# A change to a kernel

A Trainium2 kernel in raw Bass. Each change is traced through the code before it is run; then its result is given, and at the end why.

## The inputs

From the reference program:

~~~python
kernel_name = 'mk_gnn_preln_d4_gnn_r8_98f856'
~~~

The reference program's inputs, by name, type and shape:

~~~text
x: float32 [6250, 256]
src: int32 [100000]
dst: int32 [100000]
edge_type_11: int32 [100000]
L0_gnn_W_l: float32 [256, 256]
L0_gnn_W_r: float32 [256, 256]
L0_gnn_att: float32 [4, 64]
L0_gnn_bias: float32 [256]
L0_gnn_W1: float32 [256, 256]
L0_gnn_b1: float32 [256]
L0_gnn_W2: float32 [256, 256]
L0_gnn_b2: float32 [256]
L0_gnn_gamma1: float32 [256]
L0_gnn_beta1: float32 [256]
L0_gnn_gamma2: float32 [256]
L0_gnn_beta2: float32 [256]
L1_gnn_weight: float32 [256, 256]
L1_gnn_bias: float32 [256]
L1_gnn_alpha: float32 [11, 1]
L2_gnn_W1_msg: float32 [256, 256]
L2_gnn_b1_msg: float32 [256]
L2_gnn_W1_self: float32 [256, 256]
L2_gnn_b1_self: float32 [256]
L2_gnn_W2_msg: float32 [256, 256]
L2_gnn_b2_msg: float32 [256]
L2_gnn_W2_self: float32 [256, 256]
L2_gnn_b2_self: float32 [256]
L3_gnn_W_u: float32 [8, 256]
L3_gnn_b_u: float32 [8]
L3_gnn_W_v: float32 [8, 256]
~~~

## The kernel

This version passes the check below. Parts that the changes do not touch are left out, as marked.

~~~python
from contextlib import ExitStack
import numpy as np
import concourse.bass as bass
from concourse import mybir
F32 = mybir.dt.float32
I32 = mybir.dt.int32
BF16 = mybir.dt.bfloat16
ALU = mybir.AluOpType
ACT = mybir.ActivationFunctionType
AX = mybir.AxisListType
P = 128
N, D, E = (6250, 256, 100000)
NT = -(-N // P)
NP = NT * P
TAIL = N - (NT - 1) * P
ET = 784
EP = ET * P
PAIRS = ET // 2
NV = PAIRS + NT - 1
S = 2 * NV
# ... lines 21 to 25 left out
GS = 2 * VG
EG = 4
NEG = ET // EG
RG, RG0 = (6, 8)
EROWS = ET - (SB - 1) * P
HEADS0, HEADS3 = (4, 8)
WT = D + HEADS3
# ... lines 33 to 39 left out
assert NV % VG == 0 and ET % 8 == 0 and NT == GT * GT and (TAIL > 0) and EROWS > 0
# ... lines 41 to 45 left out
        self.val, self.c = (val, c)
class Turn:
    def __init__(self, val, c, total, inside):
        self.val, self.c, self.total, self.inside = val, c, total, inside
# ... lines 50 to 66 left out
def build(nc, t, out):
    with ExitStack() as top:
# ... lines 69 to 72 left out
        def sb(name, shape, dt=F32, ctx=top):
            return ctx.enter_context(nc.sbuf_tensor(own(name), shape, dt))
# ... lines 75 to 94 left out
        gidx = sb('gidx', [P, ET], I32)
        rel = sb('rel', [P, S])
        visits = sb('visits', [1, 5, VP], I32)
        node_of, pair_of, slot_of, group_of, slot0_of = (visits[0:1, k, :] for k in range(5))
        visits_by = sb('visits_by_group', [1, NEG], I32)
# ... lines 100 to 109 left out
        T0, T1, T2, T3 = (dram(f'table{i}', [NP, D]) for i in range(4))
        T4 = dram('table4', [NP, WT])
# ... lines 112 to 126 left out
        own_v, own_a, own_p = (sem(f's_own_{k}') for k in 'vap')
# ... lines 128 to 146 left out
        ring_free = [sem(f's_ring_free{b}') for b in range(RG0)]
# ... lines 148 to 150 left out
        def of_visits(eng, table, v0, regs, top):
            eng.load(regs, table[0:1, bass.ds(v0, len(regs))])
            return [eng.snap(r, min_val=0, max_val=top) for r in regs]
        def counts_of(eng, table, v0, raw, counts, base):
            eng.load(raw, table[0:1, bass.ds(v0, len(raw))])
# ... lines 156 to 162 left out
        def at_tile(view, v):
            return view[:, bass.ds(v, 1), :].rearrange('p a c -> p (a c)')
# ... lines 165 to 175 left out
        with ExitStack() as ctx:
            pss = [bank(f'ps_m{i}', ctx) for i in range(2)]
            keys_i = part(A, 0, [ET]).bitcast(I32)
# ... lines 179 to 181 left out
            ers = sb('edge_rows_i', [P, SB, 3 * P], I32, ctx)
            ere = part(A, 2000, [SB, 2 * P]).bitcast(I32)
# ... lines 184 to 190 left out
            step_i = part(A, 9200, [SB]).bitcast(I32)
            et_i = part(A, 9300, [SB]).bitcast(I32)
# ... lines 193 to 199 left out
            with phase() as block:
                @block.sync
                def _(sp):
# ... lines 203 to 205 left out
                    sp.dma_start(ere[0:EROWS, SB - 1, :], t['edge_tiles'][(SB - 1) * P:ET, 0:2 * P]).then_inc(s_meta, 16)
# ... lines 207 to 231 left out
                def _(g):
                    g.memset(ident[:, :], 0.0).then_inc(own_p, 1)
                    g.wait_ge(own_p, 1)
                    g.sem_inc(own_p, -1)
# ... lines 236 to 239 left out
                    g.affine_select(out=ident[:, :], in_=ident[:, :], compare_op=ALU.not_equal, fill=1.0, base=0, pattern=[[-1, P]], channel_multiplier=1).then_inc(own_p, 1)
                    g.wait_ge(own_p, 1)
                    g.sem_inc(own_p, -1)
# ... lines 243 to 245 left out
                    top_edge = g.to_reg(ET - 1)
# ... lines 247 to 251 left out
                def _(v):
# ... lines 253 to 307 left out
                    for c in range(SB):
                        n = min(P, ET - c * P)
                        v.wait_ge(tr_full[1], 1)
                        v.sem_inc(tr_full[1], -1)
                        v.tensor_copy(gidx[:, c * P:c * P + n], pss[1][:, 0:n])
# ... lines 313 to 317 left out
                    v.tensor_scalar(visits[0:1, 4, :], visits[0:1, 1, :], 2 * RG0 - 1, None, ALU.bitwise_and)
# ... lines 319 to 393 left out
        def ln_stats(view):
            with ExitStack() as ctx:
                st = sb('ln_parts', [P, NT, 6], F32, ctx)
                with phase() as block:
                    @block.vector
                    def _(v):
                        def stats(u):
                            v.bn_stats(st[:, bass.ds(u.val, 1), :].rearrange('p a c -> p (a c)'), at_tile(view, u.val))
# ... lines 402 to 606 left out
        def ln_pre(view, keep=None):
            def pre(a, u, hs):
                scale, bias = (rstd[:, bass.ds(u.val, 1)], nmr[:, bass.ds(u.val, 1)])
# ... lines 610 to 870 left out
                                v.wait_ge(res_free[b], 1)
                                v.sem_inc(res_free[b], -1)
                                if by_step:
                                    v.wait_ge(src_free[b], 1)
                                    v.sem_inc(src_free[b], -1)
                        @block.scalar
                        def _(a):
                            if beside:
                                beside(a)
                            for h in range(H):
                                a.wait_ge(ping, 1)
                                a.sem_inc(ping, -1)
                                x = a.activation(RL[:, h], RL[:, h], ACT.Exp)
                            x.then_inc(hot_full[0], 1)
        def one_hots(v, hot, u):
            shape = [P, GS, P]
            return v.tensor_tensor(hot, iota[:, :].unsqueeze(1).to_broadcast(shape), rel[:, bass.ds(u.val * GS, GS)].unsqueeze(2).to_broadcast(shape), ALU.is_equal)
        def weighted_one_hot(v, hot, s, wgt):
            return v.tensor_scalar(hot, iota[:, :], rel[:, bass.ds(s, 1)], wgt[:, bass.ds(s, 1)], ALU.is_equal, ALU.mult)
        def rows_count(name, n=2):
            return [Count(sem(f's_rows_{name}{b}')) for b in range(n)]
        def add_visits(v, u, regs, acc, ps, width, nbank):
            nt = of_visits(v, node_of, u.val * VG, regs, NT - 1)
            for j in range(VG):
                v.wait_ge(step_full, 1)
                v.sem_inc(step_full, -1)
                v.wait_ge(s_add.sem, u.val * VG + (j + nbank) + s_add.base)
                dst_ = at_tile(acc, nt[j])
                v.tensor_tensor(dst_, dst_, ps[(u.c * VG + j) % nbank][:, 0:width], ALU.add).then_inc(s_add.sem, 1)
        def zero_acc(v, acc_flat, nbank):
            v.memset(acc_flat, 0.0).then_inc(own_v, 1)
            v.wait_ge(own_v, 1)
            v.sem_inc(own_v, -1)
            s_add_start(v, nbank)
        def s_add_start(v, nbank):
            v.sem_inc(s_add.sem, nbank)
        def landed_groups(sp, s_rows, used, unused, ring, keep=None, kept=None):
            behind = ring // 2
            by_visit, done = (registers(sp, 'by_visit', 1), registers(sp, 'done', 1))
            def group(u):
                b = u.c % ring
                sp.wait_ge(s_rows[b].sem, (u.val - b) // ring * (16 * EG) + 16 * EG + s_rows[b].base)
                if keep:
                    keep(u, b)
                sp.sem_inc(s_landed.sem, 1)
            def release(u):
                b = u.c % ring
                counts_of(sp, visits_by[0:1, :], u.val, by_visit, done, used.base + unused)
                if kept:
                    kept(u, b)
                sp.wait_ge(used.sem, done[0])
                sp.sem_inc(ring_free[b], 1)
            for b in range(ring):
                sp.sem_inc(ring_free[b], 1)
            for t_ in turns(sp, NEG, ring, behind):
                if t_.has(0):
                    group(t_.at(0))
                if t_.has(behind):
                    release(t_.at(behind))
            for b in range(ring):
# ... lines 931 to 942 stand in the diff
                b = u.c % ring
                g.wait_ge(free[b], 1)
                g.sem_inc(free[b], -1)
# ... lines 946 to 951 stand in the diff
            NB = 4
            s_rows = rows_count(name, RG)
            with ExitStack() as ctx:
                G = sb('rows_in', [P, RG * EG, width], F32, ctx)
                idx = sb('gather_rows', [P, 2 * RG * EG], I32, ctx)
                hot = sb('hot', [P, 2, GS, P], F32, ctx)
                wgt = sb('step_weights', [P, S], F32, ctx) if weighted else None
                ps = [bank(f'ps_p{i}', ctx) for i in range(NB)]
                if fold:
                    parts = part(fold[1], 0, [2, CHAINS + 1, D])
                    total = part(fold[1], 2 * (CHAINS + 1) * D, [D])
                if own:
                    W = sb('own_weights', [P, 2, D], F32, ctx)
                    ownb = sb('own_bias', [P, D], F32, ctx)
                    h_tile = sb('own_tile', [P, D], F32, ctx)
                    hT = sb('own_T', [P, 2, P], F32, ctx)
                    psH = bank('ps_own_T', ctx)
                    psW = bank('ps_own', ctx)
                def beside(u):
                    return u.c % 2 == 0 and (not isinstance(u.val, int) or u.val // 2 < NT)
                with phase() as block:
                    @block.sync
                    def _(sp):
                        if weighted:
                            load(sp, wgt[:, :], wgt_d)
                        if fold:
                            for b in (0, 1):
                                load(sp, parts[:, b, CHAINS, :], bcast_row(fold[0]))
                        if own:
                            load(sp, W[:, :, :], kchunks(t[own[1]]))
                            load(sp, ownb[:, :], bcast_row(t[own[2]]))
                        if weighted or fold or own:
                            loaded(sp)
                            sp.sem_inc(aux_full[0], 1)
                            sp.sem_inc(aux_full[1], 1)
                        landed_groups(sp, s_rows, s_add, NB, RG)
                    @block.scalar
                    def _(a):
                        def sums_in(u):
                            b = u.c // 2 % 2
                            if beside(u):
                                a.wait_ge(src_free[b], 1)
                                a.sem_inc(src_free[b], -1)
                                a.dma_start(parts[:, b, 0:CHAINS, :], scat.rearrange('(k n) c -> n k c', k=CHAINS)[bass.ds(u.val * (P // 2), P), :, :]).then_inc(s_load[b].sem, 16)
                        def own_fill(u):
                            if beside(u):
                                a.activation(h_tile[:, :], at_tile(own[0], u.val // 2), ACT.Copy).then_inc(mid_full[0], 1)
                        def own_copyT(u):
                            if beside(u):
                                a.wait_ge(tr_full[0], 1)
                                a.sem_inc(tr_full[0], -1)
                                a.activation(hT[:, :, :].rearrange('p k n -> p (k n)'), psH[:, 0:2 * P], ACT.Copy).then_inc(lhs_full[0], 1)
                        if own:
                            for t_ in turns(a, NU, 2, 1, steady=2 * (NT - 1)):
                                if t_.has(0):
                                    own_fill(t_.at(0))
                                if t_.has(1):
                                    own_copyT(t_.at(1))
                        if fold:
                            for t_ in turns(a, 2 * NT, 4, 0):
                                sums_in(t_.at(0))
                    @block.gpsimd
                    def _(g):
                        gather(g, table, lambda k: G[:, k, 0:D], s_rows, RG, EG, ring_free, idx, 2)
                    @block.tensor
                    def _(te):
                        slots, groups, landed = (registers(te, f'{r}_{name}', VG) for r in ('slot', 'group', 'landed'))
                        def multiply(u):
# ... lines 1020 to 1024 left out
                            for j in range(VG):
                                te.wait_ge(s_landed.sem, landed[j])
                                te.wait_ge(s_add.sem, u.val * VG + (j + 1) + s_add.base)
                                for k in (0, 1):
                                    x = te.matmul(ps[(u.c * VG + j) % NB][:, 0:width], hot[:, b, 2 * j + k, :], at_tile(G, slot[j] * 2 + k), start=k == 0, stop=k == 1)
# ... lines 1030 to 1058 left out
                    def _(v):
                        regs = registers(v, f'nt_{name}', VG)
                        if width > D:
                            v.memset(G[:, :, D:width], 1.0).then_inc(own_v, 1)
# ... lines 1063 to 1071 left out
                        def hots(u):
                            b = u.c % 2
                            if weighted:
                                for j in range(GS):
                                    x = weighted_one_hot(v, hot[:, b, j, :], u.val * GS + j, wgt)
# ... lines 1077 to 1085 left out
                                v.tensor_tensor(at_tile(own[0], u.val // 2), psW[:, 0:D], ownb[:, :], ALU.add)
                        def fold_sum(u):
                            b = u.c // 2 % 2
                            if beside(u):
                                v.wait_ge(s_load[b].sem, u.val // 4 * 16 + 16 + s_load[b].base)
                                v.tensor_reduce(total, parts[:, b].rearrange('p k c -> p c k'), AX.X, ALU.add).then_inc(own_v, 1)
                        def fold_add(u):
                            if beside(u):
                                v.wait_ge(own_v, 1)
                                v.sem_inc(own_v, -1)
                                v.sem_inc(src_free[u.c // 2 % 2], 1)
                                v.wait_ge(s_add.sem, u.val * VG + NB + s_add.base)
                                x = at_tile(acc, u.val // 2)
                                v.tensor_tensor(x, x, total, ALU.add).then_inc(own_v, 1)
                                v.wait_ge(own_v, 1)
                                v.sem_inc(own_v, -1)
                        if fold:
                            for b in (0, 1):
                                v.sem_inc(src_free[b], 1)
                            for t_ in turns(v, NU, 4, 1, steady=2 * (NT - 1)):
                                if t_.has(0):
                                    hots(t_.at(0))
                                if t_.has(0):
                                    fold_sum(t_.at(0))
                                if t_.has(1):
                                    adds(t_.at(1))
                                if t_.has(0):
                                    fold_add(t_.at(0))
                            for b in (0, 1):
                                v.wait_ge(src_free[b], 1)
                                v.sem_inc(src_free[b], -1)
                        elif own:
                            for t_ in turns(v, NU, 2, 1, steady=2 * (NT - 1)):
                                if t_.has(0):
                                    hots(t_.at(0))
                                if t_.has(1):
                                    adds(t_.at(1))
                                if t_.has(1):
                                    own_out(t_.at(1))
                        else:
                            for t_ in turns(v, NU, 2, 1):
                                if t_.has(0):
                                    hots(t_.at(0))
                                if t_.has(1):
                                    adds(t_.at(1))
            s_add.base += NV + NB
            s_landed.base += NEG
            for b in range(RG):
                s_rows[b].base += 16 * EG * len(range(b, NEG, RG))
            if fold:
                for b in (0, 1):
                    s_load[b].base += 16 * len(range(b, NT, 2))
        def attention_fetch0(LG, attc, room):
            G = part(room, 0, [RG0 * EG, D])
            rows_by = part(room, RG0 * EG * D, [2, GS * P // 2]).bitcast(BF16)
            spread = part(room, RG0 * EG * D + GS * P, [2, GS * P])
            s_rows = rows_count('att0_', RG0)
            s_keep = [Count(sem(f's_keep{b}')) for b in range(RG0)]
            s_row_in = [sem(f's_row_in{b}') for b in (0, 1)]
            row_free = [sem(f's_row_free{b}') for b in (0, 1)]
            with ExitStack() as ctx:
                feat = sb('feat', [P, 2, 2 * D], F32, ctx)
                idx = sb('gather_rows', [P, RG0 * EG], I32, ctx)
                featT = sb('featT', [P, 2, 4, P], F32, ctx)
                psX = [bank(f'psX{b}', ctx) for b in (0, 1)]
                psF = [bank(f'psF{b}', ctx) for b in (0, 1)]
                psL = [bank(f'psL{b}', ctx) for b in (0, 1)]
                with phase() as block:
                    @block.sync
                    def _(sp):
                        sp.wait_ge(ping, 1)
                        sp.sem_inc(ping, -1)
                        for h in range(HEADS0):
                            load(sp, attc[h % 2 * 64:h % 2 * 64 + 64, h // 2, h:h + 1], t['L0_gnn_att'][h:h + 1, :].rearrange('a c -> c a'), allow_slow_non_contiguous=True)
                        loaded(sp)
                        sp.sem_inc(pong, 1)
                        def keep(u, b):
                            sp.dma_start(Eb[bass.ds(u.val * 2, 2), :, :].rearrange('a p c -> p a c'), G[:, b * EG:(b + 1) * EG, :].rearrange('p (a k) c -> p a (k c)', k=2)).then_inc(s_keep[b].sem, 16)
                        def kept(u, b):
                            sp.wait_ge(s_keep[b].sem, (u.val - b) // RG0 * 16 + 16 + s_keep[b].base)
                        landed_groups(sp, s_rows, s_used, 0, RG0, keep, kept)
                    @block.gpsimd
                    def _(g):
                        gather(g, T0, lambda k: G[:, k, :], s_rows, RG0, EG, ring_free, idx, 1)
                    @block.scalar
                    def _(a):
                        def rows_in(u):
                            if u.c % VG:
                                return
                            b = u.c // VG % 2
                            a.wait_ge(row_free[b], 1)
                            a.sem_inc(row_free[b], -1)
                            a.dma_start(rows_by[:, b, :], rrow_d[bass.ds(u.val * 2, GS), :].rearrange('(a q) e -> a (q e)', a=1).partition_broadcast(P).rearrange('p a e -> p (a e)')).then_inc(s_row_in[b], 16)
                        def copyF(u):
                            b = u.c % 2
                            a.wait_ge(mid_full[b], 1)
                            a.sem_inc(mid_full[b], -1)
                            a.activation(featT[:, b].rearrange('p k n -> p (k n)'), psF[b][:, :], ACT.Copy).then_inc(act_full[b], 1)
                        for t_ in turns(a, NV, 2 * VG, 9):
                            if t_.has(0):
                                rows_in(t_.at(0))
                            if t_.has(9):
                                copyF(t_.at(9))
                    @block.tensor
                    def _(te):
                        regs = registers(te, 'nt_att0', VG)
                        def fetch_xr(u):
                            b, ub = (u.c % 2, u.c // VG % 2)
                            if u.c % VG == 0:
                                te.wait_ge(hot_ready[ub], 1)
                                te.sem_inc(hot_ready[ub], -1)
                            nt = te.snap(regs[u.c % VG], min_val=0, max_val=NT - 1)
                            for k in (0, 1):
                                at = (u.c % VG * 2 + k) * P
                                x = te.matmul(psX[b][:, k * D:(k + 1) * D], spread[:, ub, at:at + P], at_tile(A256, nt), start=True, stop=True)
                            x.then_inc(res_full[b], 1)
                        def load_nt(u):
                            if u.c % VG == 0:
                                te.load(regs, node_of[0:1, bass.ds(u.val, VG)])
                        def transF(u):
                            b = u.c % 2
                            te.wait_ge(src_full[b], 1)
                            te.sem_inc(src_full[b], -1)
                            for k in range(4):
                                x = te.transpose(psF[b][:, k * P:(k + 1) * P], feat[:, b, k * P:(k + 1) * P], ident[:, :])
                            x.then_inc(mid_full[b], 1)
                        def logit(u):
                            b, gb = (u.c % 2, u.c // VG % 2)
                            te.wait_ge(act_full[b], 1)
                            te.sem_inc(act_full[b], -1)
                            if u.c % VG == 0:
                                te.wait_ge(aux_free[gb], 1)
                                te.sem_inc(aux_free[gb], -1)
                            for k in (0, 1):
                                col = (u.c % VG * 2 + k) * HEADS0
                                for c in (0, 1):
                                    x = te.matmul(psL[gb][:, col:col + HEADS0], featT[:, b, 2 * k + c, :], attc[:, c, :], start=c == 0, stop=c == 1)
                            if u.c % VG == VG - 1:
                                x.then_inc(aux_full[gb], 1)
                        te.wait_ge(pong, 1)
                        te.sem_inc(pong, -1)
                        for t_ in turns(te, NV, 2 * VG, 6):
                            if t_.has(6):
                                logit(t_.at(6))
                            if t_.has(4):
                                transF(t_.at(4))
                            if t_.has(2):
# ... lines 1233 to 1236 left out
                    def _(v):
# ... lines 1238 to 1259 left out
                        def feats(u):
                            b = u.c % 2
                            if u.c % VG == 0:
                                v.load(slots, slot0_of[0:1, bass.ds(u.val, VG)])
                                counts_of(v, group_of, u.val, groups, landed, s_landed.base)
                            slot = v.snap(slots[u.c % VG], min_val=0, max_val=2 * RG0 - 1)
# ... lines 1266 to 1268 left out
                            v.tensor_tensor(feat[:, b, :], G[:, bass.ds(slot * 2, 2), :].rearrange('p a c -> p (a c)'), psX[b][:, :], ALU.add).then_inc(own_v, 1)
# ... lines 1270 to 1275 left out
                        def logits_out(u):
# ... lines 1277 to 1281 left out
                            v.tensor_copy(LG[:, bass.ds((u.val - (VG - 1)) * 2, GS), :], psL[gb][:, 0:GS * HEADS0].rearrange('p (s h) -> p s h', h=HEADS0)).then_inc(aux_free[gb], 1)
# ... lines 1283 to 1299 left out
        def attention_sum(name, LG, heads, head_major, extras, acc, acc_flat, room):
# ... lines 1301 to 1304 left out
            Gs = part(room, LB * GS * D, [2 * GS, width])
            hot = part(room, LB * GS * D + 2 * GS * width, [2, GS, P])
            s_back_in = [sem(f's_back_in_{name}{b}') for b in range(LB)]
            back_free = [sem(f's_back_free_{name}{b}') for b in range(LB)]
            with ExitStack() as ctx:
                ps = [bank(f'ps_p{i}', ctx) for i in range(NB)]
                with phase() as block:
                    @block.sync
                    def _(sp):
                        pairs = registers(sp, f'pair_in_{name}', VG)
                        def back(u):
# ... lines 1316 to 1319 left out
                            for j in range(VG):
                                sp.dma_start(GL[:, b, j, :], Eb[bass.ds(pair[j], 1), :, :].rearrange('a p c -> p (a c)')).then_inc(s_back_in[b], 16)
# ... lines 1322 to 1324 left out
                    def _(a):
                        pairs = registers(a, f'pair_more_{name}', VG)
                        def more(u):
# ... lines 1328 to 1331 left out
                            for j in range(VG):
                                at = D
                                for table, k in [(LG, heads)] + extras:
                                    x = a.activation(Gs[:, b * GS + 2 * j:b * GS + 2 * j + 2, at:at + k], table[:, bass.ds(pair[j] * 2, 2), :], ACT.Copy)
# ... lines 1336 to 1340 left out
                    def _(te):
                        def multiply(u):
# ... lines 1343 to 1347 left out
                            for j in range(VG):
# ... lines 1349 to 1353 left out
                                for k in (0, 1):
                                    x = te.matmul(ps[(u.c * VG + j) % NB][:, 0:width], hot[:, b, 2 * j + k, :], Gs[:, b * GS + 2 * j + k, :], start=k == 0, stop=k == 1)
# ... lines 1356 to 1359 left out
                    def _(v):
# ... lines 1361 to 1367 left out
                        def scale(u):
# ... lines 1369 to 1373 left out
                            for j in range(VG):
                                w = LG[:, bass.ds(pair[j] * 2, 2), :]
                                out_ = Gs[:, b * GS + 2 * j:b * GS + 2 * j + 2, 0:D]
# ... lines 1377 to 1400 left out
        def grp(view, u, n=GT):
            return view[:, bass.ds(u.val * n, n), :]
        def column_norm(Y, gamma, beta, finish, scale_, gb, beside=None):
            with ExitStack() as ctx:
# ... lines 1405 to 1409 left out
                with phase() as block:
# ... lines 1411 to 1419 left out
                    def _(g):
                        g.memset(ones[:, 0, :], 1.0).then_inc(own_p, 1)
                        g.wait_ge(own_p, 1)
                        g.sem_inc(own_p, -1)
                        g.affine_select(out=ones[:, 1, :], in_=ones[:, 0, :], compare_op=ALU.is_ge, fill=0.0, base=TAIL - 1, pattern=[[0, P]], channel_multiplier=-1).then_inc(own_p, 1)
                        g.wait_ge(own_p, 1)
                        g.sem_inc(own_p, -1)
                        g.sem_inc(hot_full[0], 1)
                    def sums(te, rhs_of, ps, before=None):
                        def one(u):
                            if before:
                                before(u)
                            last_ = isinstance(u.val, int) and u.val == NT - 1
                            x = te.matmul(ps[:, 0:D], ones[:, 1 if last_ else 0, :], rhs_of(u), start=isinstance(u.val, int) and u.val == 0, stop=last_)
# ... lines 1434 to 1436 left out
                    def _(te):
# ... lines 1438 to 1444 left out
                        def square_group(u):
# ... lines 1446 to 1448 left out
                            for j in range(GT):
                                first = u.c == 0 and isinstance(u.val, int) and (u.val == 0) and (j == 0)
                                last_ = isinstance(u.val, int) and u.val == GT - 1 and (j == GT - 1)
# ... lines 1452 to 1523 left out
        def scatter_pass(SUP, room, table):
            Q = 4
            NQ = S // Q
            RB = 4
# ... lines 1528 to 1537 left out
            with ExitStack() as ctx:
# ... lines 1539 to 1542 left out
                idx = sb('idx', [P, RB, Q], I32, ctx)
# ... lines 1544 to 1547 left out
                with phase() as block:
                    @block.sync
                    def _(sp):
# ... lines 1551 to 1557 left out
                        def rows_in(u):
# ... lines 1559 to 1561 left out
                            sp.dma_start(srow[:, b * Q:(b + 1) * Q, :].rearrange('p q e -> p (q e)'), srcrow_d[bass.ds(u.val * Q, Q), :].rearrange('(a q) e -> a (q e)', a=1).partition_broadcast(P).rearrange('p a e -> p (a e)')).then_inc(s_load[b].sem, 16)
# ... lines 1563 to 1566 left out
                    def _(g):
                        g.memset(lower, 1.0).then_inc(own_p, 1)
                        g.wait_ge(own_p, 1)
                        g.sem_inc(own_p, -1)
                        g.iota(dump_row[:, :], [[0, 1]], base=NP, channel_multiplier=1, allow_small_or_imprecise_dtypes=True)
                        g.iota(start[:, :], [[ND, CHAINS]], base=0, channel_multiplier=0, allow_small_or_imprecise_dtypes=True)
                        g.affine_select(out=lower, in_=lower, compare_op=ALU.is_gt, fill=0.0, base=0, pattern=[[-1, P]], channel_multiplier=1).then_inc(own_p, 1)
                        g.wait_ge(own_p, 1)
                        g.sem_inc(own_p, -1)
# ... lines 1576 to 1579 left out
                        def scatter(u):
# ... lines 1581 to 1585 left out
                            for j in range(Q):
                                k = half * Q + j
                                if not isinstance(u.val, int) or u.val >= 2:
                                    g.wait_ge(s_scat[k].sem, (u.val - half) * (16 // 2) + s_scat[k].base)
                                g.reg_add(bound, nought, CHAINS * ND - 1)
                                g.indirect_dma_start(out=scat, out_offset=bass.IndirectOffsetOnAxis(ap=idx[:, b, j:j + 1], axis=0), in_=sums[:, b, j, :], in_offset=None, bounds_check=bound, oob_is_err=True, compute_op=ALU.add).then_inc(s_scat[k].sem, 16)
                        def landed(u):
                            b, half = (u.c % RB, u.c % 2)
                            if isinstance(u.val, int) and u.val >= NQ - 2:
# ... lines 1595 to 1665 left out
                                if j % 2 == 0:
                                    te.wait_ge(res_free[j // 2], 1)
                                    te.sem_inc(res_free[j // 2], -1)
                                x = te.matmul(psO[2 * b + j // 2][:, j % 2 * D:(j % 2 + 1) * D], pairs[:, b * Q + j, :], at_tile(SUP, nt[j // 2]), start=True, stop=True)
                                if j % 2:
                                    x.then_inc(res_full[j // 2], 1)
                        for t_ in turns(te, NQ, 2, 1):
                            if t_.has(0):
                                pairmm(t_.at(0))
                            if t_.has(1):
                                summm(t_.at(1))
                    @block.vector
                    def _(v):
                        v.wait_ge(aux_full[0], 1)
                        v.sem_inc(aux_full[0], -1)
                        v.wait_ge(aux_full[1], 1)
                        v.sem_inc(aux_full[1], -1)
                        v.tensor_tensor(row.rearrange('p (n k) -> p n k', k=CHAINS), source.rearrange('p (n k) -> p n k', k=CHAINS), start[:, :].unsqueeze(1).to_broadcast([P, S // CHAINS, CHAINS]), ALU.add)
                        v.tensor_scalar(away, source, -1.0, dump_row[:, 0:1], ALU.mult, ALU.add).then_inc(own_v, 1)
                        v.wait_ge(own_v, 1)
                        v.sem_inc(own_v, -1)
                        def marks(u):
                            b, rb = (u.c % 2, u.c % RB)
                            v.wait_ge(hot_free[b], 1)
                            v.sem_inc(hot_free[b], -1)
                            src = [source[:, bass.ds(u.val * Q + j, 1)] for j in range(Q)]
                            steps = bass.ds(u.val * Q, Q)
                            for j in range(Q):
                                weighted_one_hot(v, hot[:, b * Q + j, :], u.val * Q + j, wgt)
                            v.wait_ge(s_load[b].sem, (u.val - b) * (16 // 2) + 16 + s_load[b].base)
                            for j in range(Q):
                                x = v.scalar_tensor_tensor(out=marked[:, j, :], in0=srow[:, b * Q + j, :], scalar=src[j], in1=lower, op0=ALU.is_equal, op1=ALU.mult, accum_out=earlier[:, b, j:j + 1])
                            x.then_inc(own_v, 1)
                            for j in range(Q):
                                x = v.tensor_scalar(same[:, b * Q + j, :], srow[:, b * Q + j, :], src[j], None, ALU.is_equal)
                            x.then_inc(hot_full[b], 1)
                            v.wait_ge(own_v, 1)
                            v.sem_inc(own_v, -1)
                            v.scalar_tensor_tensor(out=earlier[:, b, :], in0=earlier[:, b, :], scalar=0.0, in1=away[:, steps], op0=ALU.is_gt, op1=ALU.mult).then_inc(own_v, 1)
                            v.wait_ge(own_v, 1)
                            v.sem_inc(own_v, -1)
                            v.wait_ge(slot_kept[rb], 1)
                            v.sem_inc(slot_kept[rb], -1)
                            v.tensor_tensor(idx[:, rb, :], earlier[:, b, :], row[:, steps], ALU.add).then_inc(idx_full[rb], 1)
                        for t_ in turns(v, NQ, RB, 0):
                            marks(t_.at(0))
            for b in (0, 1):
                s_load[b].base += 16 * NQ // 2
        def attention_fetch3(LG, SV, rows_room, T_room):
            R3 = 6
            NG3 = ET // GS
            AHEAD = 13
            G = part(rows_room, 0, [R3 * GS, WT])
            rows_by = part(T_room, 0, [2, GS * P // 2]).bitcast(BF16)
            spread = part(T_room, 2 * GS * P, [2, GS * P])
            s_rows = rows_count('att3_', R3)
            s_row_in = [sem(f's_row_in3{b}') for b in (0, 1)]
            row_free = [sem(f's_row_free3{b}') for b in (0, 1)]
            kept3 = [Count(sem(f's_kept3{b}')) for b in range(R3)]
            free3 = [sem(f's_slot_free3{b}') for b in range(R3)]
            read3 = [sem(f's_slot_read3{b}') for b in range(R3)]
            with ExitStack() as ctx:
                psS = [bank(f'psS{b}', ctx) for b in (0, 1)]
                idx = sb('gather_rows', [P, R3 * GS], I32, ctx)
                with phase() as block:
                    @block.sync
                    def _(sp):
                        def keep(u):
                            b = u.c % R3
                            sp.wait_ge(s_rows[b].sem, (u.val - b) // R3 * (16 * GS) + 16 * GS + s_rows[b].base)
                            for j in range(VG):
                                sp.dma_start(Eb[bass.ds(u.val * VG + j, 1), :, :].rearrange('a p (s c) -> p (a s) c', c=D), G[:, b * GS + 2 * j:b * GS + 2 * j + 2, 0:D]).then_inc(kept3[b].sem, 16)
                        def release(u):
                            b = u.c % R3
                            sp.wait_ge(kept3[b].sem, (u.val - b) // R3 * (16 * VG) + 16 * VG + kept3[b].base)
                            sp.wait_ge(read3[b], 1)
                            sp.sem_inc(read3[b], -1)
                            sp.sem_inc(free3[b], 1)
                        for b in range(R3):
                            sp.sem_inc(free3[b], 1)
                        behind = R3 // 2
                        for t_ in turns(sp, NG3, R3, behind):
                            if t_.has(0):
                                keep(t_.at(0))
                            if t_.has(behind):
                                release(t_.at(behind))
                        for b in range(R3):
                            sp.wait_ge(free3[b], 1)
                            sp.sem_inc(free3[b], -1)
                    @block.gpsimd
                    def _(g):
                        gather(g, T4, lambda k: G[:, k, :], s_rows, R3, GS, free3, idx, 1)
                    @block.scalar
                    def _(a):
                        def rows_in(u):
                            b = u.c % 2
                            a.wait_ge(row_free[b], 1)
                            a.sem_inc(row_free[b], -1)
                            a.dma_start(rows_by[:, b, :], rrow_d[bass.ds(u.val * GS, GS), :].rearrange('(a q) e -> a (q e)', a=1).partition_broadcast(P).rearrange('p a e -> p (a e)')).then_inc(s_row_in[b], 16)
                        for t_ in turns(a, NU, 2, 0):
                            rows_in(t_.at(0))
                    @block.tensor
                    def _(te):
                        regs = registers(te, 'nt_att3', VG)
                        def scores(u):
                            b = u.c % 2
                            nt = of_visits(te, node_of, u.val * VG, regs, NT - 1)
                            te.wait_ge(hot_full[b], 1)
                            te.sem_inc(hot_full[b], -1)
                            te.wait_ge(res_free[b], 1)
                            te.sem_inc(res_free[b], -1)
                            for j in range(GS):
                                x = te.matmul(psS[b][:, j * HEADS3:(j + 1) * HEADS3], spread[:, b, j * P:(j + 1) * P], at_tile(SV, nt[j // 2]), start=True, stop=True)
                            x.then_inc(res_full[b], 1)
                        for t_ in turns(te, NU, 2, 0):
                            scores(t_.at(0))
                    @block.vector
                    def _(v):
                        pairs = registers(v, 'pair_att3', VG)
                        v.memset(LG[:, :, :], 0.0).then_inc(own_v, 1)
                        v.wait_ge(own_v, 1)
                        v.sem_inc(own_v, -1)
                        for b in (0, 1):
                            v.sem_inc(res_free[b], 1)
                            v.sem_inc(row_free[b], 1)
                        def hots(u):
                            b = u.c % 2
                            v.wait_ge(s_row_in[b], 16)
                            v.sem_inc(s_row_in[b], -16)
                            v.tensor_scalar(spread[:, b, :], rows_by[:, b, :], lane_no[:, 0:1], None, ALU.is_equal).then_inc(hot_full[b], 1)
                        def scores_in(u):
                            b = u.c % 2
                            pair = of_visits(v, pair_of, u.val * VG, pairs, PAIRS - 1)
                            v.wait_ge(res_full[b], 1)
                            v.sem_inc(res_full[b], -1)
                            v.sem_inc(row_free[b], 1)
                            for j in range(VG):
                                x = LG[:, bass.ds(pair[j] * 2, 2), :]
                                v.tensor_tensor(x, x, psS[b][:, 2 * j * HEADS3:2 * (j + 1) * HEADS3].rearrange('p (s h) -> p s h', h=HEADS3), ALU.add).then_inc(own_v, 1)
                                v.wait_ge(own_v, 1)
                                v.sem_inc(own_v, -1)
                            v.sem_inc(res_free[b], 1)
                        def logits(u):
                            gb = u.c % R3
                            x = LG[:, bass.ds(u.val * GS, GS), :]
                            v.wait_ge(s_rows[gb].sem, (u.val - gb) // R3 * (16 * GS) + 16 * GS + s_rows[gb].base)
                            v.tensor_tensor(x, x, G[:, gb * GS:(gb + 1) * GS, D:WT], ALU.add).then_inc(own_v, 1)
                            v.wait_ge(own_v, 1)
                            v.sem_inc(own_v, -1)
                            v.sem_inc(read3[gb], 1)
                            v.scalar_tensor_tensor(out=x, in0=x, scalar=0.2, in1=x, op0=ALU.mult, op1=ALU.max)
                        for n in range(AHEAD + 1):
                            hots(U(n, n))
                            if n:
                                scores_in(U(n - 1, n - 1))
                        first = AHEAD + 1
                        steady = (NU - first) // R3 * R3
                        with v.Fori(0, steady // R3) as i:
                            for k in range(R3):
                                hots(U(i * R3 + (first + k), first + k))
                                scores_in(U(i * R3 + (first + k - 1), first + k - 1))
                                logits(U(i * R3 + k, k))
# ... lines 1828 to 1850 left out
        with ExitStack() as ctx:
# ... lines 1852 to 1876 left out
            dense_loop(1, 2 * D, w0, ln_pre(B256, H0), post0, nrows=2, save=[(T0, XL)], beside=lambda a: zero_sums(a, range(0, 3)), self_stages=(self_leak, self_sum, self_logit), gpsimd=self_weigh)
        with ExitStack() as L0:
# ... lines 1879 to 1887 left out
            with ExitStack() as ctx:
                xl = part(A, 0, [GT, D])
                sm = [sb(f'small{k}', [P, GT, HEADS0], F32, ctx) for k in range(4)]
                with phase() as block:
                    @block.sync
                    def _(sp):
                        def group(u):
                            sp.wait_ge(src_free[0], 1)
                            sp.sem_inc(src_free[0], -1)
                            sp.dma_start(xl[:, :, :], T0[bass.ds(u.val * (GT * P), GT * P), :].rearrange('(t p) c -> p t c', p=P)).then_inc(s_load[0].sem, 16)
# ... lines 1898 to 1912 left out
                    def _(v):
                        v.sem_inc(src_free[0], 1)
                        def join(u):
                            acc = ACCB[:, bass.ds(u.val * GT, GT), :]
                            wsum, peak, hit = (acc[:, :, D:D + 4], acc[:, :, D + 4:D + 8], acc[:, :, D + 8:D + 9])
                            e, s_, x2, x3 = (k[:, :, :] for k in sm)
                            sl = SL[:, bass.ds(u.val * GT, GT), :]
# ... lines 1920 to 2009 left out
        def add_residual(v, u, y):
            x = grp(B256, u)
            if isinstance(u.val, int) and u.val == 0:
# ... lines 2013 to 2029 left out
        with phase() as block:
            @block.scalar
            def _(a):
                def norm(u):
                    x = a.activation(at_tile(A256, u.val), at_tile(B256, u.val), ACT.Relu, bias=nmr[:, bass.ds(u.val, 1)], scale=rstd[:, bass.ds(u.val, 1)])
# ... lines 2035 to 2054 left out
        def sums_pre(acc):
            def pre(a, u, hs):
                return a.activation(hs[:, 0, :], acc[:, bass.ds(u.val, 1), 0:D].rearrange('p a c -> p (a c)'), ACT.Copy)
            return pre
        def post_conv1(v, u, ps, rows):
            y = at_tile(A256, u.val)
            dg = ACC1[:, bass.ds(u.val, 1), D:D + 1].rearrange('p a c -> p (a c)')
            v.tensor_copy(deg[:, bass.ds(u.val, 1)], dg)
# ... lines 2063 to 2071 left out
        def post_conv2(v, u, ps, rows):
# ... lines 2073 to 2076 left out
            v.scalar_tensor_tensor(out=x, in0=rows[:, 0, :], scalar=deg[:, bass.ds(u.val, 1)], in1=x, op0=ALU.mult, op1=ALU.add).then_inc(own_v, 1)
# ... lines 2078 to 2083 left out
        with ExitStack() as L3:
# ... lines 2085 to 2089 left out
            def pre_uv(a, u, hs):
                scale, bias = (rstd[:, bass.ds(u.val, 1)], nmr[:, bass.ds(u.val, 1)])
                a.activation(H4[:, bass.ds(u.val, 1), 0:D].rearrange('p a c -> p (a c)'), at_tile(B256, u.val), ACT.Relu, bias=bias, scale=scale)
                return a.activation(hs[:, 0, :], at_tile(B256, u.val), ACT.Relu, bias=bias, scale=scale)
            def post_uv(v, u, ps, rows):
                v.tensor_tensor(H4[:, bass.ds(u.val, 1), D:WT].rearrange('p a c -> p (a c)'), ps[:, 0:HEADS3], rows[:, 0, 0:HEADS3], ALU.add)
                return v.tensor_copy(at_tile(SV, u.val), ps[:, HEADS3:2 * HEADS3])
            dense_loop(1, 2 * HEADS3, w_uv, pre_uv, post_uv, nrows=1, save=[(T4, H4)])
# ... lines 2098 to 2101 left out
            with ExitStack() as ctx:
                rd = sb('denominators', [P, GT, HEADS3], F32, ctx)
                with phase() as block:
                    @block.vector
                    def _(v):
                        def final(u):
                            acc = ACC3[:, bass.ds(u.val * GT, GT), :]
# ... lines 2109 to 2142 left out
def kernel(**inputs):
# ... lines 2144 to 2154 left out
    dst = np.pad(np.asarray(inputs["dst"]), (0, pad), constant_values=N).reshape(ET, P)
    src = np.pad(np.asarray(inputs["src"]), (0, pad)).reshape(ET, P)
    typ = np.pad(np.asarray(inputs["edge_type_11"]), (0, pad), constant_values=RELS).reshape(ET, P)
# ... lines 2158 to 2164 left out
~~~

## The check

Each version is built for the chip and then run in the instruction-level simulator with its race detector on. The run must end, and the outputs must be finite and agree with the reference within bounds. A version can fail by a data race, a semaphore race, a deadlock, NaN or inf, wrong values, a read of memory that it has not written, or a refusal by the build. The simulator fills memory that was never written with NaN and refuses most reads of bytes that still belong to an earlier tile.

## Change 1, to the kernel above

~~~diff
--- before.py
+++ after.py
@@ -931,12 +931,15 @@
                 sp.wait_ge(ring_free[b], 1)
                 sp.sem_inc(ring_free[b], -1)
         def index_columns(g, u, ring, per, idx, together):
-            b, at = (u.c % (together * ring), u.c % together)
-            if at == 0:
-                n = together * per if not isinstance(u.val, int) else min(together * per, ET - u.val * per)
-                g.tensor_copy(idx[:, b * per:b * per + n], gidx[:, bass.ds(u.val * per, n)]).then_inc(own_p, 1)
+            b = u.c % (together * ring)
+            def copy(val, at):
+                n = together * per if not isinstance(val, int) else min(together * per, ET - val * per)
+                if not isinstance(val, int) or n > 0:
+                    g.tensor_copy(idx[:, at * per:at * per + n], gidx[:, bass.ds(val * per, n)]).then_inc(own_p, 1)
+            if u.c % together == 0:
                 g.wait_ge(own_p, 1)
                 g.sem_inc(own_p, -1)
+                copy(u.val + together, (b + together) % (together * ring))
             return [idx[:, b * per + j:b * per + j + 1] for j in range(per)]
         def gather(g, table, rows_of, s_rows, ring, per, free, idx, together):
             def fetch(u):
@@ -946,6 +949,7 @@
                 rows = index_columns(g, u, ring, per, idx, together)
                 for j in range(per):
                     g.indirect_dma_start(out=rows_of(b * per + j), out_offset=None, in_=table, in_offset=bass.IndirectOffsetOnAxis(ap=rows[j], axis=0)).then_inc(s_rows[b].sem, 16)
+            g.tensor_copy(idx[:, 0:together * per], gidx[:, 0:together * per]).then_inc(own_p, 1)
             for t_ in turns(g, ET // per, together * ring, 0):
                 fetch(t_.at(0))
         def plain_pass(name, table, acc, acc_flat, width, weighted, fold=None, own=None):
~~~

### Trace

1. Hunks in order.
   - `index_columns`: the Pool copy from `gidx` to `idx` now serves the visit `u.val + together`, into columns from `((b + together) % (together * ring)) * per`. The `own_p` wait moves ahead of the copy, and a copy with `n` of 0 is skipped when the visit is a Python integer.
   - `gather`: one copy of the first `together * per` columns into `idx[:, 0:together * per]` is added before the turns, with an `own_p` increment.
   - No shape changes. `idx` has 2*6*4 = 48 columns in `plain_pass`, 8*4 = 32 in `attention_fetch0` and 6*GS in `attention_fetch3`.

2. Does `own_p` stay balanced? The prologue raises it to 1. Turn 0 waits for 1, takes it to 0, and its copy raises it to 1 again; each later turn with `u.c % together == 0` does the same.
   - With `together` = 1, ring 8, 784/4 = 196 turns, turn 195 asks for visit 196: n = min(4, 784-784) = 0, so there is no copy and no increment.
   - With `together` = 2, turn 192 copies visits 194 and 195 (n = min(8, 784-776) = 8), and turn 194 asks for 196, so n = 0.
   - 196 leaves a remainder of 4 by both 8 and 12. `turns` itself is left out, so whether those last visits come as integers is not printed. On the natural split the semaphore ends at 0. Each wait has one pending increment, so no semaphore fault appears here.

3. Are indices written before the gather reads them? Turn 0 in `attention_fetch0` uses columns 0:4, written by the prologue and waited for through `own_p`. Turn 1 uses columns 4:8, written at turn 0 and waited for at turn 1. With `together` = 2, turn 1 uses columns 4:8 of the prologue's 0:8. The values agree with `gidx`, since visit v+together lands in slot (v+together) mod the period. `gidx` itself is filled by Vector in an earlier phase. This closes, and the copies are legal SBUF operands for Pool.

4. Is the target slot still in use by an older gather? First `plain_pass`, period 12. Turn 10 copies visits 12 and 13 into columns 0:8, last used by visits 0 and 1. Turn 10 has passed `g.wait_ge(free[b], 1)` for b = 4 a second time, so visit 4 was released. `landed_groups` runs `group` in order, with its `s_rows` wait, before `release`; visits 0 and 1 had therefore landed. In general the copy at u needs u-10 and u-9, and release of u-6 covers both. This caller closes.

5. `attention_fetch0`, `together` = 1, period 8. Steady case: turn 15 copies visit 16 into slot 0, last used by visit 8. Its free token is the release of visit 7. With `behind` = 8//2 = 4, `release(7)` follows `group(11)` on sp, and so follows the landing of visit 8. That is ordered.

6. First lap of the same caller. At the start sp runs `sp.sem_inc(ring_free[b], 1)` for all eight b with no landing behind them. Turns 0 to 7 consume only those tokens. Turn 7 passes `free[7]`, waits for its own index copy, then copies visit 8 into slot (7+1)%8 = 0, columns 0:4. Those columns are the offsets of visit 0's four `indirect_dma_start` calls. What orders visit 0's completion before this write?
   - `s_rows[0]` is waited on by sp (and perhaps by omitted consumers); Pool meets that order only through `release(0)`, whose token is taken at turn 8.
   - `own_p` counts only Pool copies.
   Before the change, slot 0 was rewritten at turn 8, after `free[0]`, hence after visit 0 landed. The new write is one turn too early on the first lap.

7. Could Pool's queue order cover it? The Trainium skill, on DMA, makes the completion semaphore the ordering an author has; issue position does not show that a DMA is finished. Its GPSIMD page adds that successive Pool instructions are no barrier between cores: descriptor generation uses a pair of cores, while the copy is spread over all eight. So nothing stated makes the offset read of visit 0 precede the copy at turn 7. Should the offsets be consumed strictly at issue, the hazard would vanish; the Trainium skill does not say so.

8. `attention_fetch3`, period 6: turn 5 takes `free3[5]` from the initial `sp.sem_inc(free3[b], 1)` and copies visit 6 into slot 0 while visit 0's gather has no landing ordered. The same hole occurs again. Later laps are covered: `release(u-6)` follows `keep(u-3)`, hence the landing of visit u-5.

9. Weighing: counts, values and `plain_pass` hold. The finding is the unordered write of `idx` slot 0 against visit 0's outstanding indirect gathers, at turn 7 of `attention_fetch0` and again at turn 5 of `attention_fetch3`. Wrong row fetches would be a consequence, but a race detector meets the missing order first. The forecast is a data race, with the remaining doubt in when the offsets count as read.

Verdict before the run: it fails with a data race (chance of passing: 23 in 100).

### Result

The version failed with a data race.

~~~text
RaceCondition: Single-core race (core 0)
WRITE(gather_rows) without proper synchronization with prior op READ(gather_rows) that updates s_rows_att0_0 to 16, but this WRITE only waited on s_rows_att0_0 >= 0.
Prior Instruction I-1989 :  PL DMACopy out=[dt.float32@regionB_set:[[12985, 128], [1, 256]]] in=[dt.float32@table0_set:[[256, 6272], [1, 256]], dt.int32@gather_rows_set:[[32, 128], [1, 1]], R[Pool_last_index_1987]] queue=qPoolDynamic mode=Copy oob_is_err=True cce_op=AluOpType.bypass single_packet=False ant_dge_precooked=False  update:S[s_rows_att0_0]+=16
Current Instruction I-2153 :  PL TensorCopy out=[dt.int32@gather_rows_set:[[32, 128], [1, 4]]] in=[dt.int32@gidx_set:R[Pool_tmp_2160][[784, 128], [1, 4]]]  update:S[s_own_p]++1
~~~

## Trying a fix

Step 6 found this fault. I-1989 is a gather of visit 0, reading `gather_rows` and raising `s_rows_att0_0` to 16. I-2153 is the four-column `tensor_copy` of visit 8, which waited only for 0 there. The first `ring_free[7]` token proves no landing; step 8's `free3[5]` is alike.

~~~diff
--- before.py
+++ after.py
@@ -922,4 +922,6 @@
                 sp.sem_inc(ring_free[b], 1)
             for b in range(ring):
+                if b == ring - 1:
+                    sp.wait_ge(s_rows[0].sem, 16 * EG + s_rows[0].base)
                 sp.sem_inc(ring_free[b], 1)
             for t_ in turns(sp, NEG, ring, behind):
@@ -1747,4 +1749,6 @@
                             sp.sem_inc(free3[b], 1)
                         for b in range(R3):
+                            if b == R3 - 1:
+                                sp.wait_ge(s_rows[0].sem, 16 * GS + s_rows[0].base)
                             sp.sem_inc(free3[b], 1)
                         behind = R3 // 2
~~~

The last initial token now follows the full landing of visit 0, so the copies at turn 7 and turn 5 are ordered after its offset reads. Visit 0 needs only token 0, so no cycle forms, and token counts and SBUF use stay the same. Visit `ring` still needs `release(0)`, so no later increment disturbs the new wait. Later laps are covered by `behind`. The remaining doubt is the omitted `turns` code and the final `own_p` balance in its tail. Chance of passing: 87 in 100.

The patched version passed the check.

The pass confirms that the two held-back tokens supply the missing order; the patched version was not run on a chip. The patch cures the fault but over-orders: at turns 7 and 5 the gather waits too, though only the copy needs it, and `plain_pass`, which step 4 had closed, gets the same wait at its sixth token. Neither hunk was tested alone. "Later laps are covered" agrees with step 5.

## Why change 1 failed

Rule, from the message: the checker holds an offset read open until its gather's increment arrives, so an index slot may be rewritten only behind a wait that follows that gather's landing, or behind an explicit Pool drain. Before the change the copy came one turn later, behind the slot's own returned token.

Chip harm is unclear: turn 7's `own_p` wait covers turn 6's copy, queued behind visit 0's gathers on FIFO cores, so harm depends on offsets being read after descriptor generation.

The trace in hindsight. The forecast was right, by the real cause. Step 6 decided it, and steps 2, 4 and 5, on counts and reuse distances, hold.

The result settles step 7's doubt for the checker: the offset read lasts until the increment. On a chip that stays open. Step 7's remark that the cores are not held together missed turn 7's `own_p` wait: every core has finished turn 6's copy, and so has passed visit 0's gathers in its queue. Step 8's second fault was not run to a message of its own; the patched version closes it by the same rule, with no run to show that hunk needed. Step 2's tail rested on the left-out `turns`; the pass shows no fault there.

To carry over. When index copies for indirect gathers are moved ahead of the visit that uses them, recount on the first lap which landing the current turn's free token proves, because initial tokens prove none. Either the index ring needs enough extra slots that the slot being rewritten belongs to a visit already shown to have landed, or something that the copy waits for has to follow that landing, be it the initial token that admits the first reuse or a wait of the copying engine itself.
